# A change to a kernel

A Trainium2 kernel in raw Bass. Each change is traced through the code before it is run; then its result is given, and at the end why.

## The inputs

The reference program's inputs, by name, type and shape:

~~~text
x: float32 [32, 56, 56, 256]
L0_conv_dw_kernel: float32 [3, 3, 1, 256]
L0_conv_dw_bias: float32 [256]
L0_conv_pw_kernel: float32 [1, 1, 256, 256]
L0_conv_pw_bias: float32 [256]
L0_conv_gamma: float32 [256]
L0_conv_beta: float32 [256]
L0_conv_moving_mean: float32 [256]
L0_conv_moving_var: float32 [256]
L1_conv_w1: float32 [512, 512]
L1_conv_b1: float32 [512]
L1_conv_w2: float32 [512]
L1_conv_b2: float32 []
L1_conv_w_y: float32 [256]
~~~

## The kernel

This version passes the check below. Parts that the changes do not touch are left out, as marked.

~~~python
import numpy as np
from contextlib import ExitStack
import concourse.bass as bass
from concourse import mybir
B, H, W, C = 32, 56, 56, 256
HID = 512
P = 128
CK = C // P
NB = 16
HALVES = B // NB
WI = P // NB
T = W // WI
COLS = W * NB
PADX = 2
RROW = (W + 2 * PADX) * NB
# ... lines 16 to 30 stand in the diff
OUT_OF_RANGE = B * H * W
def ring_point(r, i):
    if i < 0 or i >= max(1, 8 * r):
        return None
# ... lines 35 to 43 left out
        for level in range(STAGE_LEVELS * s, STAGE_LEVELS * (s + 1)):
            seq += [(level, g) for g in range(GROUPS - 1 - s, -1, -1)]
    return seq
def shape_tables():
# ... lines 48 to 52 left out
    coef = np.zeros((P, TILES * WIN), np.float32)
    wrap = np.zeros((P, LEVELS // BODY_LEVELS), np.float32)
    img = np.arange(B)
    for c, (level, g) in enumerate(tile_sequence()):
        for q in range(Q):
            r = RINGS - Q + 1 - Q * g + q
            rows = slice(B * q, B * (q + 1))
# ... lines 60 to 63 left out
            t = level + 1
            at = ring_point(r, t) if r >= 1 and g < GROUPS else None
            if at is None:
                continue
            y, x = at
            near = [where[p] for p in ((y - 1, x), (y + 1, x), (y, x - 1), (y, x + 1)) if p in where]
            before = [p for p in near if p < (r, t)]
# ... lines 71 to 83 stand in the diff
        side[:, j] = 1.0 / np.where(wi == edge, inner - 1, inner)
# ... lines 85 to 93 stand in the diff
            return ctx.enter_context(nc.sbuf_tensor(name, shape, dt))
        def sem(name):
            return ctx.enter_context(nc.semaphore(name))
        x_tok = sb("x_tok", [P, X_SLOTS, T * C])
        relu_rows = sb("relu_rows", [P, R_SLOTS, CK, RROW])
        dw_rows = sb("dw_rows", [P, D_SLOTS, CK, DROW])
        nsum = sb("nsum", [P, N_SLOTS, CK, COLS])
        gn_out = sb("gn_out", [P, O_SLOTS, T, 2 * C])
        ident = sb("ident", [P, P])
# ... lines 103 to 110 stand in the diff
        b2_col = sb("b2_col", [P, 1])
        side_sb = sb("side_sb", [P, 4])
        bias_rows = sb("bias_rows", [P, C + HID], bf16)
# ... lines 114 to 124 stand in the diff
        assert TILES * WIN + GROUPS * HIST * 2 <= R_SLOTS * CK * RROW
        dd = dw_rows[:, :, :, :].rearrange("p a b c -> p (a b c)")
        row_sb = dd[0:1, 0:TILES * Q].bitcast(i32)
        oo = gn_out[:, :, :, :].rearrange("p a b c -> p (a b c)")
        def part(n, k, size):
            at = part.at
# ... lines 131 to 142 stand in the diff
        o = 9 * C
        w1b = su[:, o:o + CK * HID].rearrange("p (k n) -> p k n", k=CK); o += CK * HID
        pw_t = su[:, o:o + CK * C].rearrange("p (k n) -> p k n", k=CK); o += CK * C
        dwb_b = su[:, o:o + CK * P].rearrange("p (k n) -> p k n", k=CK); o += CK * P
        cst_b = su[:, o:o + CK * P].rearrange("p (k n) -> p k n", k=CK); o += CK * P
# ... lines 148 to 153 stand in the diff
        psum = ctx.enter_context(nc.psum_tensor("psum", [P, 8, 512], f32))
        x_ps = psum[:, 0:2, :].rearrange("p a n -> p (a n)")
        cv_ps = psum[:, 2:4, :]
        CH = COLS // 2
        x_in = [sem(f"x_in{i}") for i in range(X_SLOTS)]
        wts_in = sem("wts_in")
        setup_pe, setup_v, setup_a, setup_p = sem("setup_pe"), sem("setup_v"), sem("setup_a"), sem("setup_p")
        x_transposed = sem("x_transposed")
        row_ready = sem("row_ready")
        centre_ready = sem("centre_ready")
        centre_read = sem("centre_read")
        conv_step = sem("conv_step")
        dw_ready = sem("dw_ready")
        nsum_ready = sem("nsum_ready")
        gn_ready = sem("gn_ready")
        gn_copied = sem("gn_copied")
# ... lines 170 to 190 stand in the diff
        out_rows = out.rearrange("b h w c -> (b h w) c")
        N_W = 17
        def row_steps(eng, step):
            with eng.Fori(0, HALVES) as h:
                for k in range(UNROLL):
                    step(h, k, k)
                with eng.Fori(1, H // UNROLL) as j:
                    for k in range(UNROLL):
                        step(h, j * UNROLL + k, UNROLL + k)
                for k in range(H, LAST_STEP + 1):
                    step(h, k, k)
        def levels(eng, tile):
            c0 = 1
# ... lines 204 to 217 stand in the diff
            bc = lambda a, n: a.partition_broadcast(P)
            loads = [
                (gam, bc(gamma, C)), (bet, bc(beta, C)), (mme, bc(mmean, C)), (mva, bc(mvar, C)),
# ... lines 221 to 227 stand in the diff
            for dst, src in loads:
                sp.dma_start(dst, src).then_inc(wts_in, 16)
            for k in range(CK):
                sp.dma_start(taps[:, k, :], dwk.rearrange("a b o (k p) -> k p (a b o)", p=P)[k],
                             allow_slow_non_contiguous=True).then_inc(wts_in, 16)
            sp.dma_start(dwb_c, dwb.rearrange("(k p) -> p k", p=P),
                         allow_slow_non_contiguous=True).then_inc(wts_in, 16)
            sp.wait_ge(setup_pe, 7)
            def step(h, k, kk):
                if kk < H:
# ... lines 238 to 245 stand in the diff
                             ).then_inc(stored[zz % O_SLOTS], 16)
            with sp.Fori(0, HALVES) as h:
                for k in range(UNROLL):
                    step(h, k, k)
                with sp.Fori(1, H // UNROLL) as j:
                    for k in range(UNROLL):
                        step(h, j * UNROLL + k, UNROLL + k)
                for k in range(H, LAST_STEP + 3):
                    step(h, k, k)
            for i in range(O_SLOTS):
                sp.wait_ge(stored[i], 16 + 16 * HALVES * (H // O_SLOTS))
            sp.dma_start(row_sb, load_row).then_inc(tabs_in, 16)
# ... lines 258 to 275 stand in the diff
            pool.memset(relu_rows[:, :, :, :], 0.0)
            pool.memset(dw_rows[:, :, :, :], 0.0)
            pool.memset(s_col[:, :], 0.0).then_inc(setup_p, 1)
            pool.wait_ge(setup_p, 2)
            pool.affine_select(out=ident[:, :], in_=ident[:, :], compare_op=ALU.not_equal, fill=1.0,
                               base=0, pattern=[[-1, P]], channel_multiplier=1).then_inc(setup_p, 1)
            for i in range(O_SLOTS):
# ... lines 283 to 313 stand in the diff
                act.sem_inc(stored[i], 16)
# ... lines 315 to 380 stand in the diff
            def link(ins):
                done[0] += 1
                ins.then_inc(setup_v, 1)
                dve.wait_ge(setup_v, done[0])
            dve.wait_ge(wts_in, 16 * (N_W + 1))
            link(dve.tensor_scalar(t0, mva, EPS, None, ALU.add))
# ... lines 387 to 408 left out
            link(dve.tensor_tensor(cst, cst, psum[:, 0, 0:C], ALU.add))
            assert done[0] == SETUP_CST
            dve.wait_ge(setup_pe, 2)
            link(dve.tensor_copy(pw_t[:, 0, :], psum[:, 1, 0:C]))
            link(dve.tensor_copy(pw_t[:, 1, :], psum[:, 1, C:2 * C]))
            link(dve.tensor_copy(cst_b, psum[:, 2, 0:C].rearrange("p (k n) -> p k n", k=CK)))
# ... lines 415 to 422 stand in the diff
            link(dve.tensor_copy(brow[:, 0:C], cst))
            link(dve.tensor_tensor(brow[:, C:C + HID], b1_r, psum[:, 7, :], ALU.add))
            for i, p in enumerate((0, 32, 64)):
                link(dve.tensor_copy(bias_rows[p:p + 1, :], brow[p:p + 1, :]))
                if i < 2:
                    for p2 in (0, 32, 64)[i + 1:]:
                        link(dve.tensor_copy(bias_rows[p2:p2 + 1, :], brow[p2:p2 + 1, :]))
                        link(dve.tensor_tensor(brow2[p2:p2 + 1, :], brow[p2:p2 + 1, :],
                                               bias_rows[p2:p2 + 1, :], ALU.subtract))
                        link(dve.tensor_copy(brow[p2:p2 + 1, :], brow2[p2:p2 + 1, :]))
            assert done[0] == SETUP_V
            dve.sem_inc(dw_ready, 1)
# ... lines 435 to 488 stand in the diff
                    step(h, k, k)
                first = half_ops(UNROLL)
                body = half_ops(2 * UNROLL) - first
                with dve.Fori(1, H // UNROLL) as j:
                    ops["n"] = h * HALF_OPS + (first - body) + j * body
                    for k in range(UNROLL):
                        step(h, j * UNROLL + k, UNROLL + k)
                ops["n"] = h * HALF_OPS + half_ops(H)
                for k in range(H, LAST_STEP + 1):
# ... lines 498 to 560 stand in the diff
            for k in range(CK):
                last = pe.matmul(psum[:, 0, 0:C], dwb_b[:, k, :], pw[:, k, :], start=k == 0, stop=k == CK - 1)
            last.then_inc(setup_pe, 1)
            pe.wait_ge(setup_v, SETUP_CST)
            for k in range(CK):
                for m in range(CK):
                    pe.transpose(psum[:, 1, C * m + P * k:C * m + P * (k + 1)], pw[:, k, P * m:P * (m + 1)], ident[:, :])
            for k in range(CK):
                pe.transpose(psum[:, 2, P * k:P * (k + 1)], cst[:, P * k:P * (k + 1)], ident[:, :])
                last = pe.transpose(psum[:, 2, C + P * k:C + P * (k + 1)], wy_row[:, P * k:P * (k + 1)], ident[:, :])
            last.then_inc(setup_pe, 1)
            pe.wait_ge(setup_v, SETUP_T)
            for k in range(CK):
                for m in range(CK):
                    last = pe.matmul(psum[:, 4 + k, :], pw_t[:, m, P * k:P * (k + 1)], w1b[:, m, :],
                                     start=m == 0, stop=m == CK - 1)
            last.then_inc(setup_pe, 1)
            for bank, lhs in ((6, wy_b), (7, cst_b)):
                for m in range(CK):
                    last = pe.matmul(psum[:, bank, :], lhs[:, m, :], w1b[:, m, :], start=m == 0, stop=m == CK - 1)
                last.then_inc(setup_pe, 1)
            pe.wait_ge(setup_v, SETUP_V)
# ... lines 583 to 589 stand in the diff
                pe.wait_ge(row_ready, 1 + h * (2 * H) + 2 * k + c)
                for t in range(T):
                    last = pe.transpose(x_ps[:, P * t:P * (t + 1)],
                                        x_tok[:, kk % X_SLOTS, t * C + c * P:t * C + (c + 1) * P], ident[:, :])
                last.then_inc(x_transposed, 1)
            def centre_taps(h, y, yy, c):
                pe.wait_ge(row_ready, 1 + h * (2 * H) + 2 * y + 2)
                pe.wait_ge(centre_read, 1 + h * (2 * H) + 2 * y + c)
                for half in range(2):
                    for kx in range(3):
                        at = 2 * kx * NB + half * CH
                        last = pe.matmul(cv_ps[:, half, 0:CH], diag[:, c, kx, :],
                                         relu_rows[:, yy % R_SLOTS, c, at:at + CH], start=kx == 0, stop=kx == 2)
                last.then_inc(centre_ready, 1)
            def to_tokens(h, z, zz, i):
                if i == 0:
                    pe.wait_ge(nsum_ready, h * H + z + 1)
                pe.wait_ge(gn_copied, 1 + h * (4 * H) + (4 * z + i - 1 if zz or i else 0))
                for t in range(2 * i, min(2 * i + 2, T)):
                    bank = 4 + 2 * (i % 2) + t % 2
                    pe.matmul(psum[:, bank, 0:C], pick[:, :], bias_rows[:, 0:C], start=True, stop=False)
                    for c in range(CK):
                        pe.matmul(psum[:, bank, 0:C], dw_rows[:, zz % D_SLOTS, c, NB + P * t:NB + P * (t + 1)],
                                  pw[:, c, :], start=False, stop=c == CK - 1)
                    for c in range(CK):
                        last = pe.transpose(psum[:, bank, C + P * c:C + P * (c + 1)],
# ... lines 616 to 676 stand in the diff
           "L1_conv_w1", "L1_conv_b1", "L1_conv_w2", "L1_conv_b2", "L1_conv_w_y"]
def kernel(**inputs):
    import concourse.bacc as bacc
# ... lines 680 to 685 left out
    for n, a in named:
        arrays[n] = a
        aps.append(nc.dram_tensor(n, a.shape, mybir.dt.from_np(a.dtype), kind="ExternalInput").ap())
# ... lines 689 to 693 left out
~~~

## The check

Each version is built for the chip and then run in the instruction-level simulator with its race detector on. The run must end, and the outputs must be finite and agree with the reference within bounds. A version can fail by a data race, a semaphore race, a deadlock, NaN or inf, wrong values, a read of memory that it has not written, or a refusal by the build. The simulator fills memory that was never written with NaN and refuses most reads of bytes that still belong to an earlier tile.

## Change 1, to the kernel above

~~~diff
--- before.py
+++ after.py
@@ -16,15 +16,17 @@
 DROW = (W + 2) * NB
 R_SLOTS, D_SLOTS, X_SLOTS, N_SLOTS, O_SLOTS = 8, 4, 2, 2, 2
 UNROLL = 8
-LAST_STEP = H + 4
+LAST_STEP = H + 5
 EPS = 1e-3
 RINGS = H // 2
 Q = P // B
 GROUPS = RINGS // Q
 LEVELS = 8 * RINGS
 STAGE_LEVELS = LEVELS // GROUPS
-BODY_LEVELS = 4
+BODY_LEVELS = 8
+U_SLOTS, TILE_SLOTS, OUT_SLOTS, AHEAD = 4, 8, 4, 2
 TILES = 1 + sum(STAGE_LEVELS * (GROUPS - s) for s in range(GROUPS))
+WRAP_LEVEL = 6
 WIN = 13
 PAD = 7
 HIST = PAD + LEVELS + 1
@@ -71,13 +73,14 @@
             for r2, i2 in before:
                 if t == 8 * r - 1 and i2 == 0:
                     assert before.count((r, 0)) == 1 and before.count((r - 1, 0)) == 1
-                    assert level % BODY_LEVELS == 2 and g == GROUPS - 1 - level // STAGE_LEVELS
+                    assert level % BODY_LEVELS == WRAP_LEVEL and g == GROUPS - 1 - level // STAGE_LEVELS
                     wrap[rows, level // BODY_LEVELS] = 1.0 / len(near)
                     continue
                 d = t - i2
                 assert (r2 == r and d == 1) or (r2 == r - 1 and 1 <= d <= 7)
                 col = WIN - 2 if r2 == r else WIN - 1 - 2 * (d - 1)
-                coef[rows, c * WIN + col] = 1.0 / len(near)
+                n = GROUPS - level // STAGE_LEVELS
+                coef[rows, (c - n + 1 + 2 * g) * WIN + col] = 1.0 / len(near)
     side = np.zeros((P, 4), np.float32)
     wi = np.arange(P) // NB
     for j, (edge, inner) in enumerate(((0, 4), (WI - 1, 4), (0, 3), (WI - 1, 3))):
@@ -85,9 +88,11 @@
     return load_row, store_row, coef, wrap, side
 def build(nc, x, dwk, dwb, pwk, pwb, gamma, beta, mmean, mvar, w1, b1, w2, b2, wy,
           load_row, store_row, coef, wrap, side, scratch, out):
-    f32, bf16, i32 = mybir.dt.float32, mybir.dt.bfloat16, mybir.dt.int32
+    f32, f32r = mybir.dt.float32, mybir.dt.float32r
+    bf16, i32 = mybir.dt.bfloat16, mybir.dt.int32
     ALU = mybir.AluOpType
     ACT = mybir.ActivationFunctionType
+    AX = mybir.AxisListType
     ctx = ExitStack()
     with ctx:
         def sb(name, shape, dt=f32):
@@ -103,8 +108,10 @@
         pw = sb("pw", [P, CK, C])
         taps = sb("taps", [P, CK, 9])
         diag = sb("diag", [P, CK, 3, P])
-        w1_g = sb("w1_g", [P, CK, HID])
-        w1_n = sb("w1_n", [P, CK, HID])
+        w1_hi = sb("w1_hi", [P, 2 * CK, HID], f32r)
+        w1_lo = sb("w1_lo", [P, 2 * CK, HID], f32r)
+        u_hi = sb("u_hi", [P, U_SLOTS, 2 * C], f32r)
+        u_lo = sb("u_lo", [P, U_SLOTS, 2 * C], f32r)
         v_row = sb("v_row", [P, HID])
         w2_row = sb("w2_row", [P, HID])
         wy_row = sb("wy_row", [P, C])
@@ -114,11 +121,11 @@
         pick = sb("pick", [P, P], bf16)
         store_idx = sb("store_idx", [P, TILES], i32)
         s_col = sb("s_col", [P, GROUPS])
-        y_col = sb("y_col", [P, 2])
+        y_lvl = sb("y_lvl", [P, 2, GROUPS + 1])
         wrap_tmp = sb("wrap_tmp", [P, 1])
-        win_tmp = sb("win_tmp", [P, WIN])
+        win_tmp = sb("win_tmp", [P, GROUPS, WIN])
         wrap_sb = sb("wrap_sb", [P, LEVELS // BODY_LEVELS])
-        idx_col = sb("idx_col", [P, 4], i32)
+        idx_col = sb("idx_col", [P, OUT_SLOTS], i32)
         rr = relu_rows[:, :, :, :].rearrange("p a b c -> p (a b c)")
         coef_sb = rr[:, 0:TILES * WIN]
         hist = rr[:, TILES * WIN:TILES * WIN + GROUPS * HIST * 2].rearrange("p (g n) -> p g n", g=GROUPS)
@@ -131,12 +138,11 @@
             part.at += k * size
             return oo[:, at:at + k * size].rearrange("p (k n) -> p k n", k=k)
         part.at = 0
-        x_tile = part("x_tile", 4, 2 * C)
-        u_t = part("u_t", 2, 2 * C)
+        x_tile = part("x_tile", TILE_SLOTS, 2 * C)
         pre_s = part("pre_s", 2, HID)
         th = part("th", 2, HID)
-        o_tile = part("o_tile", 4, C)
-        prod = part("prod", 1, HID)
+        o_tile = part("o_tile", OUT_SLOTS, C)
+        prod = x_tok[:, 0, 0:HID]
         assert part.at <= O_SLOTS * T * 2 * C
         su = gn_out[:, :, :, :].rearrange("p a b c -> p (a b c)")
         gam, bet, mme, mva, pwb_r, inv, cst, t0, t1 = (su[:, C * i:C * (i + 1)] for i in range(9))
@@ -148,6 +154,7 @@
         wy_b = su[:, o:o + CK * P].rearrange("p (k n) -> p k n", k=CK); o += CK * P
         b1_r = su[:, o:o + HID]; o += HID
         dwb_c = su[:, o:o + CK]; o += CK
+        w1a = su[:, o:o + CK * HID].rearrange("p (k n) -> p k n", k=CK); o += CK * HID
         brow = x_tok[:, 0, 0:C + HID]
         brow2 = x_tok[:, 0, C + HID:2 * (C + HID)]
         assert o <= O_SLOTS * T * 2 * C
@@ -170,21 +177,23 @@
         stored = [sem(f"stored{i}") for i in range(O_SLOTS)]
         tabs_in = sem("tabs_in")
         hist_zero = sem("hist_zero")
-        tile_in = [sem(f"tile_in{i}") for i in range(4)]
+        tile_in = [sem(f"tile_in{i}") for i in range(TILE_SLOTS)]
         u_ready = sem("u_ready")
-        ut_ready = sem("ut_ready")
+        hi_ready = sem("hi_ready")
+        lo_ready = sem("lo_ready")
         pre_ready = sem("pre_ready")
         pres_ready = sem("pres_ready")
         th_ready = sem("th_ready")
         y_ready = sem("y_ready")
         hist_ready = sem("hist_ready")
+        win_ready = sem("win_ready")
         s_ready = sem("s_ready")
         wrap_step = sem("wrap_step")
         out_ready = sem("out_ready")
         idx_ready = sem("idx_ready")
         out_stored = sem("out_stored")
         pool_gate = sem("pool_gate")
-        tile_out = [sem(f"tile_out{i}") for i in range(4)]
+        tile_out = [sem(f"tile_out{i}") for i in range(OUT_SLOTS)]
         x_v = x.rearrange("b h (w t) c -> h b w (t c)", t=T)
         sc_rows = scratch.rearrange("h w b t n -> (h w b t) n")
         sc_v = scratch.rearrange("h w (b a) t n -> h (w b) a (t n)", a=HALVES)
@@ -204,14 +213,20 @@
             for s in range(GROUPS):
                 n = GROUPS - s
                 iters = STAGE_LEVELS // BODY_LEVELS
-                with eng.Fori(0, iters) as it:
+                def body(it):
                     for l in range(BODY_LEVELS):
                         for j in range(n):
-                            k = l * n + j
-                            tile(c0 + k + it * (BODY_LEVELS * n), c0 + k,
-                                 (c0 + k) // 4 + it * n, s * STAGE_LEVELS + it * BODY_LEVELS + l,
-                                 n, j, l, s * iters + it)
+                            cc = c0 + l * n + j
+                            tile(cc + it * (BODY_LEVELS * n), cc, it,
+                                 s * STAGE_LEVELS + it * BODY_LEVELS + l, n, j, l, s * iters + it)
+                last_stage = s == GROUPS - 1
+                with eng.Fori(0, iters - last_stage) as it:
+                    body(it)
+                if last_stage:
+                    body(iters - 1)
                 c0 += STAGE_LEVELS * n
+        def times(cc, it, n, slots):
+            return cc // slots + it * (BODY_LEVELS * n // slots)
         block = ctx.enter_context(nc.Block())
         @block.sync
         def _(sp):
@@ -221,7 +236,7 @@
                 (pwb_r, bc(pwb, C)), (wy_row[:, :], bc(wy, C)), (w2_row[:, :], bc(w2, HID)),
                 (b1_r, bc(b1, HID)), (b2_col[:, :], bc(b2, 1)),
                 (pw[:, :, :], pwk.rearrange("a b (k p) n -> p (a b k) n", p=P)),
-                (w1_g[:, :, :], w1[0:C, :].rearrange("(k p) n -> p k n", p=P)),
+                (w1a, w1[0:C, :].rearrange("(k p) n -> p k n", p=P)),
                 (w1b, w1[C:2 * C, :].rearrange("(k p) n -> p k n", p=P)),
                 (side_sb[:, :], side), (store_idx[:, :], store_row), (wrap_sb[:, :], wrap),
             ]
@@ -238,8 +253,8 @@
                     sp.wait_ge(x_transposed, 1 + h * (2 * H) + (2 * k - 2 if kk >= 2 else 0))
                     sp.dma_start(x_tok[:, kk % X_SLOTS, :],
                                  x_v[k, bass.ds(h, NB, HALVES), :, :]).then_inc(x_in[kk % X_SLOTS], 16)
-                if kk >= 7:
-                    store(h, k - 7, kk - 7)
+                if kk >= 8:
+                    store(h, k - 8, kk - 8)
             def store(h, z, zz):
                 sp.wait_ge(gn_copied, 1 + h * (4 * H) + 4 * z + 4)
                 sp.dma_start(sc_v[z, :, h, :], gn_out[:, zz % O_SLOTS, :, :].rearrange("p t n -> p (t n)")
@@ -258,18 +273,18 @@
             sp.dma_start(coef_sb, coef).then_inc(tabs_in, 16)
             sp.wait_ge(tabs_in, 32)
             regs = [sp.alloc_register(f"row{q}") for q in range(Q)]
-            def load(c, cc, per_slot, *_):
+            def load(c, cc, *_):
                 sp.load(regs, row_sb[0:1, bass.ds(c * Q, Q)])
                 sp.wait_ge(out_ready, c + 1)
                 for q in range(Q):
                     row = sp.snap(regs[q], min_val=0, max_val=(H * WI - 1) * B * T + T - 1)
-                    sp.dma_start(x_tile[B * q:B * (q + 1), cc % 4, :],
-                                 sc_rows[bass.ds(row, B, T), :]).then_inc(tile_in[cc % 4], 16)
-            load(0, 0, 0)
+                    sp.dma_start(x_tile[B * q:B * (q + 1), cc % TILE_SLOTS, :],
+                                 sc_rows[bass.ds(row, B, T), :]).then_inc(tile_in[cc % TILE_SLOTS], 16)
+            load(0, 0)
             levels(sp, load)
         @block.gpsimd
         def _(pool):
-            pool.sem_inc(out_stored, 4)
+            pool.sem_inc(out_stored, OUT_SLOTS)
             pool.memset(ident[:, :], 0.0).then_inc(setup_p, 1)
             pool.memset(pick[:, :], 0.0)
             pool.memset(bias_rows[:, :], 0.0)
@@ -283,31 +298,30 @@
                 pool.wait_ge(stored[i], 16 + 16 * HALVES * (H // O_SLOTS))
             pool.memset(hist, 0.0).then_inc(hist_zero, 1)
             pool.wait_ge(wts_in, 16 * (N_W + 1))
-            def store(c, cc, per_slot, *_):
+            def store(c, cc, it, level, n, *_):
+                slot = cc % OUT_SLOTS
                 pool.wait_ge(out_stored, c + 1)
                 pool.sem_inc(pool_gate, 1)
-                pool.tensor_copy(idx_col[:, cc % 4:cc % 4 + 1], store_idx[:, bass.ds(c, 1)]).then_inc(idx_ready, 1)
+                pool.tensor_copy(idx_col[:, slot:slot + 1], store_idx[:, bass.ds(c, 1)]).then_inc(idx_ready, 1)
                 pool.wait_ge(idx_ready, c + 1)
                 pool.sem_inc(pool_gate, 1)
-                pool.wait_ge(out_ready, 4 + c + 1)
+                pool.wait_ge(out_ready, TILE_SLOTS + c + 1)
                 pool.sem_inc(pool_gate, 1)
-                pool.indirect_dma_start(out_rows, bass.IndirectOffsetOnAxis(idx_col[:, cc % 4:cc % 4 + 1], 0),
-                                        o_tile[:, cc % 4, :], None, bounds_check=OUT_OF_RANGE - 1,
-                                        oob_is_err=False).then_inc(tile_out[cc % 4], 16)
+                pool.indirect_dma_start(out_rows, bass.IndirectOffsetOnAxis(idx_col[:, slot:slot + 1], 0),
+                                        o_tile[:, slot, :], None, bounds_check=OUT_OF_RANGE - 1,
+                                        oob_is_err=False).then_inc(tile_out[slot], 16)
                 if cc:
-                    before = per_slot if cc % 4 else per_slot - 1
-                    pool.wait_ge(tile_out[(cc - 1) % 4], 16 * (before + 1))
+                    pool.wait_ge(tile_out[(cc - 1) % OUT_SLOTS], 16 * (times(cc - 1, it, n, OUT_SLOTS) + 1))
                     pool.sem_inc(out_stored, 1)
-            store(0, 0, 0)
+            store(0, 0, 0, 0, 0)
             levels(pool, store)
-            for i in range(4):
-                pool.wait_ge(tile_out[i], 16 * len(range(i, TILES, 4)))
+            for i in range(OUT_SLOTS):
+                pool.wait_ge(tile_out[i], 16 * len(range(i, TILES, OUT_SLOTS)))
         @block.scalar
         def _(act):
             act.wait_ge(setup_v, 1)
             act.activation(t1, t0, ACT.Sqrt).then_inc(setup_a, 1)
             act.sem_inc(row_ready, 1)
-            act.sem_inc(ut_ready, 2)
             act.sem_inc(th_ready, 2)
             act.sem_inc(gn_copied, 1)
             for i in range(O_SLOTS):
@@ -315,66 +329,58 @@
             act.wait_ge(setup_p, 3)
             act.wait_ge(setup_pe, 7)
             act.wait_ge(setup_v, SETUP_V)
+            def relu(h, k, kk, c):
+                act.wait_ge(x_transposed, 1 + h * (2 * H) + 2 * k + c + 1)
+                if c == 0:
+                    act.wait_ge(dw_ready, 1 + h * H + (k - 5 if kk >= 6 else 0))
+                act.activation(relu_rows[:, kk % R_SLOTS, c, PADX * NB:PADX * NB + COLS].rearrange(
+                                   "p (w t b) -> p t b w", t=T, b=NB),
+                               x_ps[:, 0:COLS].rearrange("p (t b w) -> p t b w", b=NB, w=WI),
+                               ACT.Relu).then_inc(row_ready, 1)
+            def copy_out(h, z, zz, i):
+                edge = zz in (0, H - 1)
+                tiles = range(2 * i, min(2 * i + 2, T))
+                act.wait_ge(gn_ready, 1 + h * (4 * H) + 4 * z + i + 1)
+                if i == 0:
+                    act.wait_ge(stored[zz % O_SLOTS], 16 + h * (8 * H) + 8 * (z - zz % 2))
+                bank = 4 + 2 * (i % 2)
+                act.activation(gn_out[:, zz % O_SLOTS, tiles[0]:tiles[-1] + 1, 0:C],
+                               psum[:, bank:bank + len(tiles), 0:C], ACT.Copy)
+                inner = [t for t in tiles if t not in (0, T - 1)]
+                for t in tiles:
+                    if t in (0, T - 1):
+                        col = (2 if edge else 0) + (t == T - 1)
+                        last = act.activation(gn_out[:, zz % O_SLOTS, t, C:2 * C],
+                                              psum[:, bank + t % 2, C:2 * C], ACT.Copy,
+                                              scale=side_sb[:, col:col + 1])
+                if inner:
+                    b0 = bank + inner[0] % 2
+                    last = act.activation(gn_out[:, zz % O_SLOTS, inner[0]:inner[-1] + 1, C:2 * C],
+                                          psum[:, b0:b0 + len(inner), C:2 * C], ACT.Copy,
+                                          scale=1.0 / (3 if edge else 4))
+                last.then_inc(gn_copied, 1)
             def step(h, k, kk):
-                if kk < H:
-                    for c in range(CK):
-                        act.wait_ge(x_transposed, 1 + h * (2 * H) + 2 * k + c + 1)
-                        if c == 0:
-                            act.wait_ge(dw_ready, 1 + h * H + (k - 5 if kk >= 6 else 0))
-                        act.activation(relu_rows[:, kk % R_SLOTS, c, PADX * NB:PADX * NB + COLS].rearrange(
-                                           "p (w t b) -> p t b w", t=T, b=NB),
-                                       x_ps[:, 0:COLS].rearrange("p (t b w) -> p t b w", b=NB, w=WI),
-                                       ACT.Relu).then_inc(row_ready, 1)
-                z, zz = k - 5, kk - 5
-                if 0 <= zz < H:
-                    edge = zz in (0, H - 1)
-                    for i in range(4):
-                        tiles = range(2 * i, min(2 * i + 2, T))
-                        act.wait_ge(gn_ready, 1 + h * (4 * H) + 4 * z + i + 1)
-                        if i == 0:
-                            act.wait_ge(stored[zz % O_SLOTS], 16 + h * (8 * H) + 8 * (z - zz % 2))
-                        bank = 4 + 2 * (i % 2)
-                        act.activation(gn_out[:, zz % O_SLOTS, tiles[0]:tiles[-1] + 1, 0:C],
-                                       psum[:, bank:bank + len(tiles), 0:C], ACT.Copy)
-                        inner = [t for t in tiles if t not in (0, T - 1)]
-                        for t in tiles:
-                            if t in (0, T - 1):
-                                col = (2 if edge else 0) + (t == T - 1)
-                                last = act.activation(gn_out[:, zz % O_SLOTS, t, C:2 * C],
-                                                      psum[:, bank + t % 2, C:2 * C], ACT.Copy,
-                                                      scale=side_sb[:, col:col + 1])
-                        if inner:
-                            b0 = bank + inner[0] % 2
-                            last = act.activation(gn_out[:, zz % O_SLOTS, inner[0]:inner[-1] + 1, C:2 * C],
-                                                  psum[:, b0:b0 + len(inner), C:2 * C], ACT.Copy,
-                                                  scale=1.0 / (3 if edge else 4))
-                        last.then_inc(gn_copied, 1)
+                for c in range(CK):
+                    if kk < H:
+                        relu(h, k, kk, c)
+                    if 0 <= kk - 6 < H:
+                        copy_out(h, k - 6, kk - 6, 2 * c)
+                        copy_out(h, k - 6, kk - 6, 2 * c + 1)
             row_steps(act, step)
-            def copy_u(c, cc):
+            def high_part(c, cc):
                 act.wait_ge(u_ready, c + 1)
                 act.wait_ge(pre_ready, c + 1)
-                act.activation(u_t[:, cc % 2, :], psum[:, cc % 2, :], ACT.Copy).then_inc(ut_ready, 1)
-            def tile(c, cc, *_, ahead=2):
-                if ahead:
-                    copy_u(c + ahead, cc + ahead)
+                act.activation(u_hi[:, cc % U_SLOTS, :], psum[:, cc % 4, :], ACT.Copy).then_inc(hi_ready, 1)
+            def tile(c, cc, *_):
+                if not isinstance(c, int) or c + AHEAD < TILES:
+                    high_part(c + AHEAD, cc + AHEAD)
                 act.wait_ge(pres_ready, 4 + c + 1)
                 act.wait_ge(y_ready, c + 1)
                 act.activation(th[:, cc % 2, :], pre_s[:, cc % 2, :], ACT.Tanh).then_inc(th_ready, 1)
-            copy_u(0, 0)
-            copy_u(1, 1)
+            for c in range(AHEAD):
+                high_part(c, c)
             tile(0, 0)
-            c0 = 1
-            for s in range(GROUPS):
-                n = GROUPS - s
-                per, iters = BODY_LEVELS * n, STAGE_LEVELS // BODY_LEVELS
-                last_stage = s == GROUPS - 1
-                with act.Fori(0, iters - last_stage) as it:
-                    for k in range(per):
-                        tile(c0 + k + it * per, c0 + k)
-                if last_stage:
-                    for k in range(TILES - per, TILES):
-                        tile(k, k, ahead=2 if k + 2 < TILES else 0)
-                c0 += STAGE_LEVELS * n
+            levels(act, tile)
         @block.vector
         def _(dve):
             done = [0]
@@ -415,8 +421,10 @@
             link(dve.tensor_copy(wy_b, psum[:, 2, C:2 * C].rearrange("p (k n) -> p k n", k=CK)))
             assert done[0] == SETUP_T
             dve.wait_ge(setup_pe, 3)
-            for k in range(CK):
-                link(dve.tensor_copy(w1_n[:, k, :], psum[:, 4 + k, :]))
+            for k in range(2 * CK):
+                w = w1a[:, k, :] if k < CK else psum[:, 2 + k, :]
+                link(dve.tensor_copy(w1_hi[:, k, :], w))
+                link(dve.tensor_tensor(w1_lo[:, k, :], w, w1_hi[:, k, :].bitcast(f32), ALU.subtract))
             dve.wait_ge(setup_pe, 4)
             link(dve.tensor_copy(v_row[:, :], psum[:, 6, :]))
             dve.wait_ge(setup_pe, 5)
@@ -435,54 +443,72 @@
             dve.sem_inc(centre_read, 1)
             dve.sem_inc(pres_ready, 4)
             dve.sem_inc(y_ready, 2)
-            dve.sem_inc(s_ready, GROUPS)
-            dve.sem_inc(out_ready, 4)
+            dve.sem_inc(s_ready, 1)
+            dve.sem_inc(lo_ready, 4)
+            dve.sem_inc(out_ready, TILE_SLOTS)
             ops = {"n": 0}
             HALF_OPS = half_ops()
             def chain(ins):
                 ops["n"] = ops["n"] + 1
                 ins.then_inc(conv_step, 1)
                 return ops["n"]
+            def conv_chain(h, y, yy, c):
+                dst = dw_rows[:, yy % D_SLOTS, c, NB:NB + COLS]
+                steps = []
+                for ky in (0, 2):
+                    if not 0 <= yy + 2 * (ky - 1) < H:
+                        continue
+                    for kx in range(3):
+                        src = relu_rows[:, (yy + 2 * (ky - 1)) % R_SLOTS, c, 2 * kx * NB:2 * kx * NB + COLS]
+                        w = taps[:, c, 3 * ky + kx:3 * ky + kx + 1]
+                        steps.append((src, w))
+                def one(i, src, w):
+                    if i == 0:
+                        dve.wait_ge(centre_ready, h * (2 * H) + 2 * y + c + 1)
+                        return dve.scalar_tensor_tensor(
+                            out=dst.rearrange("p (a n) -> p a n", a=2),
+                            in0=src.rearrange("p (a n) -> p a n", a=2), scalar=w,
+                            in1=cv_ps[:, :, 0:CH], op0=ALU.mult, op1=ALU.add)
+                    return dve.scalar_tensor_tensor(out=dst, in0=src, scalar=w, in1=dst, op0=ALU.mult, op1=ALU.add)
+                for i, (src, w) in enumerate(steps):
+                    n = chain(one(i, src, w))
+                    yield
+                    dve.wait_ge(conv_step, n)
+                    if i == 0:
+                        dve.sem_inc(centre_read, 1)
+            def sum_chain(h, z, zz):
+                dst = nsum[:, zz % N_SLOTS, :, :]
+                dve.wait_ge(gn_ready, 1 + h * (4 * H) + (4 * (z - 1) if zz >= 2 else 0))
+                mid = dw_rows[:, zz % D_SLOTS, :, :]
+                n = chain(dve.tensor_tensor(dst, mid[:, :, 0:COLS], mid[:, :, 2 * NB:2 * NB + COLS], ALU.add))
+                for dz in (-1, 1):
+                    if 0 <= zz + dz < H:
+                        yield
+                        dve.wait_ge(conv_step, n)
+                        n = chain(dve.tensor_tensor(dst, dst, dw_rows[:, (zz + dz) % D_SLOTS, :, NB:NB + COLS], ALU.add))
+                yield
+                dve.wait_ge(conv_step, n)
+                dve.sem_inc(nsum_ready, 1)
             def step(h, k, kk):
-                y, yy = k - 3, kk - 3
+                y, yy, z, zz = k - 3, kk - 3, k - 5, kk - 5
+                first, second = [], []
                 if 0 <= yy < H:
-                    kys = [ky for ky in (0, 2) if 0 <= yy + 2 * (ky - 1) < H]
-                    for c in range(CK):
-                        dst = dw_rows[:, yy % D_SLOTS, c, NB:NB + COLS]
-                        def src(ky, kx):
-                            r = (yy + 2 * (ky - 1)) % R_SLOTS
-                            return relu_rows[:, r, c, 2 * kx * NB:2 * kx * NB + COLS]
-                        rows = [(ky, kx) for ky in kys for kx in range(3)]
-                        for i, (ky, kx) in enumerate(rows):
-                            w = taps[:, c, 3 * ky + kx:3 * ky + kx + 1]
-                            if i == 0:
-                                dve.wait_ge(centre_ready, h * (2 * H) + 2 * y + c + 1)
-                                if c == 0:
-                                    dve.wait_ge(row_ready, 1 + h * (2 * H) + (2 * y + 6 if yy + 2 < H else 2 * H))
-                                    dve.wait_ge(gn_ready, 1 + h * (4 * H) + (4 * (y - 3) if yy >= 4 else 0))
-                                n = chain(dve.scalar_tensor_tensor(
-                                    out=dst.rearrange("p (a n) -> p a n", a=2),
-                                    in0=src(ky, kx).rearrange("p (a n) -> p a n", a=2), scalar=w,
-                                    in1=cv_ps[:, :, 0:CH], op0=ALU.mult, op1=ALU.add))
-                                dve.wait_ge(conv_step, n)
-                                dve.sem_inc(centre_read, 1)
-                            else:
-                                n = chain(dve.scalar_tensor_tensor(out=dst, in0=src(ky, kx), scalar=w, in1=dst,
-                                                                   op0=ALU.mult, op1=ALU.add))
-                                dve.wait_ge(conv_step, n)
+                    dve.wait_ge(row_ready, 1 + h * (2 * H) + (2 * y + 6 if yy + 2 < H else 2 * H))
+                    dve.wait_ge(gn_ready, 1 + h * (4 * H) + (4 * (y - 3) if yy >= 4 else 0))
+                    first.append(conv_chain(h, y, yy, 0))
+                if 0 <= zz < H:
+                    second.append(sum_chain(h, z, zz))
+                if 0 <= yy < H:
+                    second.append(conv_chain(h, y, yy, 1))
+                while first or second:
+                    for queue in (first, second):
+                        while queue:
+                            if next(queue[0], queue) is queue:
+                                queue.pop(0)
+                                continue
+                            break
+                if 0 <= yy < H:
                     dve.sem_inc(dw_ready, 1)
-                z, zz = k - 4, kk - 4
-                if 0 <= zz < H:
-                    dst = nsum[:, zz % N_SLOTS, :, :]
-                    dve.wait_ge(gn_ready, 1 + h * (4 * H) + (4 * (z - 1) if zz >= 2 else 0))
-                    mid = dw_rows[:, zz % D_SLOTS, :, :]
-                    last = dve.tensor_tensor(dst, mid[:, :, 0:COLS], mid[:, :, 2 * NB:2 * NB + COLS], ALU.add)
-                    for dz in (-1, 1):
-                        if 0 <= zz + dz < H:
-                            dve.wait_ge(conv_step, chain(last))
-                            last = dve.tensor_tensor(dst, dst, dw_rows[:, (zz + dz) % D_SLOTS, :, NB:NB + COLS], ALU.add)
-                    dve.wait_ge(conv_step, chain(last))
-                    dve.sem_inc(nsum_ready, 1)
             with dve.Fori(0, HALVES) as h:
                 ops["n"] = h * HALF_OPS
                 for k in range(UNROLL):
@@ -498,63 +524,81 @@
                     step(h, k, k)
             dve.wait_ge(tabs_in, 32)
             dve.wait_ge(hist_zero, 1)
-            def add_s(c, cc, n, j):
-                dve.wait_ge(pre_ready, 2 + c + 1)
+            def low_part(c, cc):
+                dve.wait_ge(hi_ready, c + 1)
+                slot = cc % U_SLOTS
+                dve.tensor_tensor(u_lo[:, slot, :], psum[:, cc % 4, :], u_hi[:, slot, :].bitcast(f32),
+                                  ALU.subtract).then_inc(lo_ready, 1)
+            def add_s(c, cc, level, g):
+                dve.wait_ge(pre_ready, 4 + c + 1)
                 dve.wait_ge(th_ready, c + 1)
-                dve.wait_ge(s_ready, GROUPS + c - n)
-                g = n - 1 - j
+                dve.wait_ge(s_ready, level + 1)
                 dve.scalar_tensor_tensor(out=pre_s[:, cc % 2, :], in0=v_row[:, :], scalar=s_col[:, g:g + 1],
                                          in1=psum[:, 4 + cc % 4, :], op0=ALU.mult,
                                          op1=ALU.add).then_inc(pres_ready, 1)
-            def finish(c, cc, per_slot, level, n, j, l, body):
-                g = n - 1 - j if n else GROUPS
-                y = y_col[:, cc % 2:cc % 2 + 1]
+            def dot(c, cc, y):
                 dve.wait_ge(th_ready, 2 + c + 1)
-                dve.tensor_tensor_reduce(out=prod[:, 0, :], in0=th[:, cc % 2, :], in1=w2_row[:, :], scale=1.0,
+                dve.tensor_tensor_reduce(out=prod, in0=th[:, cc % 2, :], in1=w2_row[:, :], scale=1.0,
                                          scalar=b2_col[:, 0:1], op0=ALU.mult, op1=ALU.add,
                                          accum_out=y).then_inc(y_ready, 1)
+            def finish(c, cc, y):
+                dve.wait_ge(y_ready, 2 + c + 1)
+                dve.wait_ge(out_stored, c + 1)
+                dve.scalar_tensor_tensor(out=o_tile[:, cc % OUT_SLOTS, :], in0=wy_row[:, :], scalar=y,
+                                         in1=x_tile[:, cc % TILE_SLOTS, 0:C], op0=ALU.mult,
+                                         op1=ALU.add).then_inc(out_ready, 1)
+            def next_s(c, level, n, l, body, ys):
                 dve.wait_ge(y_ready, 2 + c + 1)
                 own = (level + PAD) * 2
-                inner = own + 1
-                if n:
-                    dve.tensor_copy(hist[:, g, bass.ds(own, 1)], y)
-                    for q in range(1, Q):
-                        last = dve.tensor_copy(hist[B * q:B * (q + 1), g, bass.ds(inner, 1)],
-                                               y_col[B * (q - 1):B * q, cc % 2:cc % 2 + 1])
-                if g > 0:
-                    last = dve.tensor_copy(hist[0:B, g - 1, bass.ds(inner, 1)],
-                                           y_col[B * (Q - 1):P, cc % 2:cc % 2 + 1])
+                dve.tensor_copy(hist[:, 0:n, bass.ds(own, 1)], ys[:, 0:n].rearrange("p (g o) -> p g o", o=1))
+                for q in range(Q):
+                    src = ys[B * ((q - 1) % Q):B * ((q - 1) % Q + 1), (q == 0):n]
+                    if q or n > 1:
+                        last = dve.tensor_copy(hist[B * q:B * (q + 1), 0:n - (q == 0), bass.ds(own + 1, 1)],
+                                               src.rearrange("p (g o) -> p g o", o=1))
                 last.then_inc(hist_ready, 1)
-                if n:
-                    dve.wait_ge(hist_ready, c + 1)
-                    dve.scalar_tensor_tensor(out=win_tmp[:, :], in0=hist[:, g, bass.ds(level * 2 + 3, WIN)],
-                                             scalar=1.0, in1=coef_sb[:, bass.ds(c * WIN, WIN)], op0=ALU.mult,
-                                             op1=ALU.mult, accum_out=s_col[:, g:g + 1]).then_inc(s_ready, 1)
-                    if l == 2 and j == 0:
-                        dve.wait_ge(s_ready, GROUPS + c)
-                        dve.tensor_tensor(wrap_tmp[:, :], hist[:, g, 2 * PAD:2 * PAD + 1],
-                                          hist[:, g, 2 * PAD + 1:2 * PAD + 2], ALU.add).then_inc(wrap_step, 1)
-                        dve.wait_ge(wrap_step, 2 * body + 1)
-                        dve.scalar_tensor_tensor(out=s_col[:, g:g + 1], in0=wrap_tmp[:, :],
-                                                 scalar=wrap_sb[:, bass.ds(body, 1)], in1=s_col[:, g:g + 1],
-                                                 op0=ALU.mult, op1=ALU.add).then_inc(wrap_step, 1)
-                        dve.wait_ge(wrap_step, 2 * body + 2)
-                dve.wait_ge(out_stored, c + 1)
-                dve.scalar_tensor_tensor(out=o_tile[:, cc % 4, :], in0=wy_row[:, :], scalar=y,
-                                         in1=x_tile[:, cc % 4, 0:C], op0=ALU.mult,
-                                         op1=ALU.add).then_inc(out_ready, 1)
-            add_s(0, 0, 1, 0)
-            finish(0, 0, 0, 0, 0, 0, 0, 0)
-            waiting = []
-            def tile(*a):
-                c, cc, per_slot, level, n, j, l, body = a
-                add_s(c, cc, n, j)
+                dve.wait_ge(hist_ready, level + 2)
+                first = c - (n - 1)
+                dve.tensor_tensor(win_tmp[:, 0:n, :], hist[:, 0:n, bass.ds(level * 2 + 3, WIN)],
+                                  coef_sb[:, bass.ds(first * WIN, n * WIN)].rearrange("p (g w) -> p g w", g=n),
+                                  ALU.mult).then_inc(win_ready, 1)
+                dve.wait_ge(win_ready, level + 1)
+                dve.tensor_reduce(s_col[:, 0:n], win_tmp[:, 0:n, :], axis=AX.X, op=ALU.add).then_inc(s_ready, 1)
+                if l == WRAP_LEVEL:
+                    g = n - 1
+                    dve.tensor_tensor(wrap_tmp[:, :], hist[:, g, 2 * PAD:2 * PAD + 1],
+                                      hist[:, g, 2 * PAD + 1:2 * PAD + 2], ALU.add).then_inc(wrap_step, 1)
+                    dve.wait_ge(s_ready, level + 2)
+                    dve.wait_ge(wrap_step, 2 * body + 1)
+                    dve.scalar_tensor_tensor(out=s_col[:, g:g + 1], in0=wrap_tmp[:, :],
+                                             scalar=wrap_sb[:, bass.ds(body, 1)], in1=s_col[:, g:g + 1],
+                                             op0=ALU.mult, op1=ALU.add).then_inc(wrap_step, 1)
+                    dve.wait_ge(wrap_step, 2 * body + 2)
+            def y_of(level, g):
+                return y_lvl[:, level % 2, g:g + 1]
+            for c in range(AHEAD):
+                low_part(c, c)
+            centre_y = y_of(1, GROUPS)
+            add_s(0, 0, 0, 0)
+            low_part(AHEAD, AHEAD)
+            dot(0, 0, centre_y)
+            dve.wait_ge(y_ready, 2 + 1)
+            dve.tensor_copy(hist[0:B, GROUPS - 1, 2 * PAD + 1:2 * PAD + 2],
+                            y_lvl[B * (Q - 1):P, 1, GROUPS:GROUPS + 1]).then_inc(hist_ready, 1)
+            before = [centre_y]
+            def tile(c, cc, it, level, n, j, l, body):
+                g = n - 1 - j
+                add_s(c, cc, level, g)
+                if not isinstance(c, int) or c + AHEAD < TILES:
+                    low_part(c + AHEAD, cc + AHEAD)
                 if j:
-                    finish(*waiting.pop())
-                waiting.append(a)
+                    dot(c - 1, cc - 1, y_of(l, g + 1))
+                finish(c - 1, cc - 1, y_of(l, g + 1) if j else y_of(l - 1, 0))
                 if j == n - 1:
-                    finish(*waiting.pop())
+                    dot(c, cc, y_of(l, 0))
+                    next_s(c, level, n, l, body, y_lvl[:, l % 2, 0:GROUPS])
             levels(dve, tile)
+            finish(TILES - 1, TILES - 1, y_of(BODY_LEVELS - 1, 0))
         @block.tensor
         def _(pe):
             pe.wait_ge(setup_v, SETUP_DIAG)
@@ -583,7 +627,7 @@
             pe.sem_inc(setup_pe, 2)
             pe.sem_inc(x_transposed, 1)
             pe.sem_inc(gn_ready, 1)
-            pe.sem_inc(pre_ready, 2)
+            pe.sem_inc(pre_ready, 4)
             def transpose_row(h, k, kk, c):
                 if c == 0:
                     pe.wait_ge(x_in[kk % X_SLOTS], h * (8 * H) + 8 * (k - kk % 2) + 16)
@@ -616,61 +660,56 @@
                                             nsum[:, zz % N_SLOTS, c, P * t:P * (t + 1)], ident[:, :])
                 last.then_inc(gn_ready, 1)
             def step(h, k, kk):
-                y, yy, z, zz = k - 3, kk - 3, k - 5, kk - 5
+                y, yy, z, zz = k - 3, kk - 3, k - 6, kk - 6
                 for c in range(CK):
-                    if 0 <= yy < H:
-                        centre_taps(h, y, yy, c)
+                    if 0 <= yy < H and c == 0:
+                        centre_taps(h, y, yy, 0)
                     if kk < H:
                         transpose_row(h, k, kk, c)
+                    if 0 <= yy < H and c == 0:
+                        centre_taps(h, y, yy, 1)
                     if 0 <= zz < H:
                         to_tokens(h, z, zz, 2 * c)
                         to_tokens(h, z, zz, 2 * c + 1)
             row_steps(pe, step)
-            def transpose_tile(c, cc, per_slot):
-                pe.wait_ge(tile_in[cc % 4], 16 * Q * (per_slot + 1))
-                pe.wait_ge(ut_ready, c + 1)
+            def transpose_tile(c, cc, it, n):
+                slot = cc % TILE_SLOTS
+                pe.wait_ge(tile_in[slot], 16 * Q * (times(cc, it, n, TILE_SLOTS) + 1))
+                pe.wait_ge(lo_ready, c + 1)
                 for k in range(4):
-                    last = pe.transpose(psum[:, cc % 2, P * k:P * (k + 1)], x_tile[:, cc % 4, P * k:P * (k + 1)], ident[:, :])
+                    last = pe.transpose(psum[:, cc % 4, P * k:P * (k + 1)], x_tile[:, slot, P * k:P * (k + 1)], ident[:, :])
                 last.then_inc(u_ready, 1)
             def hidden(c, cc):
-                pe.wait_ge(ut_ready, 2 + c + 1)
+                pe.wait_ge(lo_ready, 4 + c + 1)
                 pe.wait_ge(pres_ready, c + 1)
                 bank = psum[:, 4 + cc % 4, :]
                 pe.matmul(bank, pick[:, :], bias_rows[:, C:C + HID], start=True, stop=False)
-                for k in range(4):
-                    w = (w1_g if k < CK else w1_n)[:, k % CK, :]
-                    last = pe.matmul(bank, u_t[:, cc % 2, P * k:P * (k + 1)], w, start=False, stop=k == 3)
+                for k in range(2 * CK):
+                    hi = u_hi[:, cc % U_SLOTS, P * k:P * (k + 1)]
+                    lo = u_lo[:, cc % U_SLOTS, P * k:P * (k + 1)]
+                    pe.matmul(bank, hi, w1_hi[:, k, :], start=False, stop=False)
+                    pe.matmul(bank, hi, w1_lo[:, k, :], start=False, stop=False)
+                    last = pe.matmul(bank, lo, w1_hi[:, k, :], start=False, stop=k == 2 * CK - 1)
                 last.then_inc(pre_ready, 1)
-            transpose_tile(0, 0, 0)
-            transpose_tile(1, 1, 0)
-            hidden(0, 0)
-            c0 = 1
-            for s in range(GROUPS):
-                n = GROUPS - s
-                per, iters = BODY_LEVELS * n, STAGE_LEVELS // BODY_LEVELS
-                last_stage = s == GROUPS - 1
-                with pe.Fori(0, iters - last_stage) as it:
-                    for k in range(per):
-                        cc = c0 + k
-                        transpose_tile(cc + 1 + it * per, cc + 1, (cc + 1) // 4 + it * n)
-                        hidden(cc + it * per, cc)
-                if last_stage:
-                    for cc in range(TILES - per, TILES):
-                        if cc + 1 < TILES:
-                            transpose_tile(cc + 1, cc + 1, (cc + 1) // 4)
-                        hidden(cc, cc)
-                c0 += STAGE_LEVELS * n
+            def tile(c, cc, it, level, n, *_):
+                if not isinstance(c, int) or c + AHEAD < TILES:
+                    transpose_tile(c + AHEAD, cc + AHEAD, it, n)
+                hidden(c, cc)
+            for c in range(AHEAD):
+                transpose_tile(c, c, 0, 0)
+            tile(0, 0, 0, 0, 0)
+            levels(pe, tile)
 SETUP_DIAG = 1 + 6 + CK + 3 + 1 + CK + 3
 SETUP_CST = SETUP_DIAG + 3 * CK + 1
 SETUP_T = SETUP_CST + 4
-SETUP_V = SETUP_T + CK + 1 + 2 + (1 + 6) + (1 + 3) + 1
+SETUP_V = SETUP_T + 4 * CK + 1 + 2 + (1 + 6) + (1 + 3) + 1
 def half_ops(steps=LAST_STEP + 1):
     n = 0
     for k in range(steps):
         if 0 <= k - 3 < H:
             n += CK * 3 * sum(0 <= k - 3 + d < H for d in (-2, 2))
-        if 0 <= k - 4 < H:
-            n += 1 + sum(0 <= k - 4 + d < H for d in (-1, 1))
+        if 0 <= k - 5 < H:
+            n += 1 + sum(0 <= k - 5 + d < H for d in (-1, 1))
     return n
 _INPUTS = ["x", "L0_conv_dw_kernel", "L0_conv_dw_bias", "L0_conv_pw_kernel", "L0_conv_pw_bias",
            "L0_conv_gamma", "L0_conv_beta", "L0_conv_moving_mean", "L0_conv_moving_var",
~~~

### Trace

1. The hunks, in order.
 - Constants: LAST_STEP = 61, BODY_LEVELS = 8, U_SLOTS 4, TILE_SLOTS 8, OUT_SLOTS 4, AHEAD 2, WRAP_LEVEL 6.
 - Tables: `coef` columns are reordered within a level.
 - SBUF: w1_hi/w1_lo/u_hi/u_lo in f32r, y_lvl, a wider win_tmp; `prod` moves to x_tok, `w1a` to the setup area.
 - Semaphores: tile_in ×8, hi_ready, lo_ready, win_ready; ut_ready goes.
 - `levels`: the last body is peeled; `times` is new.
 - sp: stores lag 8. pool: slot names. act: relu and copy_out interleaved, then high_part.
 - dve: hi/lo split, interleaved chains, per-level next_s.
 - pe: reordered conv step, four u banks, three matmuls per k.
 - SETUP_V and half_ops change.

2. Constants. H=56, RINGS=28, Q=4, GROUPS=7, LEVELS=224, STAGE_LEVELS=32, iters=4. TILES = 1+32·28 = 897. The wrap point has t=8r-1, level=8r-2, so level%8=6, which fits WRAP_LEVEL. For g = n-1 in stage s, r = 29-4g-4+q = 25-4g+q; with g=6-s, r=1+4s+q. Level 8r-2 runs from 32s+6 to 32s+30, all inside stage s. The second assert holds.

3. Coef columns. For stage s, g goes from n-1 down, so c = first+(n-1-g). Then c-n+1+2g = first+g, so column first+g holds group g. next_s is called at j=n-1 with c the level's last tile, so `first = c - (n-1)` matches.

4. SBUF growth. w1_hi+w1_lo: 2·4·512·4 = 16384 B; u_hi+u_lo: 2·4·512·4 = 16384 B; the two removed w1 tensors free 8192 B. Net about +24.6 KB plus small items. Named large tensors: COLS=896, RROW=960, DROW=928, T=7. x_tok 2·1792·4=14336; relu_rows 8·2·960·4=61440; dw_rows 4·2·928·4=29696; nsum 2·2·896·4=14336; gn_out 2·7·512·4=28672; ident 512; pw 2048; taps 72; diag 3072; w1 16384; u 16384; v, w2, wy 5120; bias_rows 1536; pick 256; store_idx 3588; side, s_col, y_lvl, win_tmp (364), wrap (112) under 700. Sum: 14336+61440=75776; 105472; 119808; 148480; 153200 with ident/pw/taps/diag (5704 → 154184); 186952 with w1 and u; 192072; 193864; 197452; about 198200. Usable per the Trainium skill's SBUF page is about 208 KiB = 212992. It fits by more than 14 KB.

5. gn_out sub-areas: 7168 floats. x_tile 8·512=4096, pre_s 1024, th 1024, o_tile 1024: 7168 exactly, so `part.at <= 7168` holds. Setup area: 2304+1024 (w1b)+512+256+256+256(wy_b)+512+2+1024 = 6146; the first nine are 9C=2304. It fits 7168. `prod` in x_tok[0] follows the conv phase, whose x_tok readers (PE transposes) precede; dve's gn_ready and dw chain follow row_ready. brow lay there in setup only.

6. Does dw store area clash: row_sb is dd[0:1, 0:3588] of 7424. coef: 897·13=11661, hist 7·HIST·2 with HIST=232 gives 3248, total 14909 ≤ 15360. Closed.

7. DVE setup counts. The loop over 4 k's makes 2 links each: 8 = 4·CK. Old count CK; the rest unchanged. psum[:, 2+k] for k=2,3 gives banks 4,5, as before. w1a arrives in wts_in; N_W's list entry is replaced in place. Setup_pe 3 guards banks 4,5. Each f32r write rounds, and w1_lo subtracts the rounded value; the link waits on the first.

8. Conv steps, PE against ACT. ACT relu for step kk, c needs x_transposed 1+2k+c+1. PE step order: centre_taps(c=0), transpose(c=0), centre_taps(c=1), transpose_tokens 0,1, transpose(c=1), tokens 2,3. centre_taps(y=k-3,c=1) needs row_ready ≥ 1+2y+2 = 2k-3, i.e. row k-3 done, and centre_read ≥ 1+2y+1. The latter needs DVE's first op for c=0 of row y, which needs row_ready 1+2y+6 = 2k+1 = rows up to y+2=k-1. ACT has done rows to k-1 in step k-1. No cycle with row k. transpose_row k, c waits row_ready 1+2k+c: c=1 needs relu(k,0), which needs x_transposed 2k+2, signalled by transpose(k,0) before. relu(k,0) also waits dw_ready 1+(k-5), i.e. rows through k-6 finished; R_SLOTS 8: slot of k-8, whose last reader is row k-6 (y+2... reads y-2=k-8). Right. DVE row k-6 is done in DVE step k-3.

9. Tokens z=k-6: nsum_ready z+1 from DVE step z+5=k-1. DVE step k-1 does sum of z and conv of y=k-4; its conv c=1 needs centre_ready from PE step k-1. Done before. ACT copy_out(k-6, 0,1) after relu(k,0); PE tokens i waits gn_copied 1+4z+i-1, so i=1 needs copy_out i=0 ... banks 4+2(i%2): i reuses i-2's banks, waits through i-2's copy (count 1+4z+i-1 means i-1 copies of this row done, indices 0..i-2). Right. ACT at relu(k,1) needs transpose(k,1), which follows tokens 0,1 on PE; token 1 waits copy of i=-1, prior row. No cycle. Tokens 2 waits copy 0, issued by ACT between the relus. relu(k,1) precedes copies 2,3; transposes precede too. Closed.

10. Ring buffers. Conv writes dw slot y%4 over row y-4, whose readers are sums for y-3 and below and token matmuls of z=y-4. Step wait: gn_ready 1+4(y-3) → tokens through row y-4 finished on PE. In step k, y=k-3: tokens y-4=k-7, done in PE step k-1. Sum z=k-5=y-2 reads rows y-3, y-2, y-1: slots distinct from y's. Sum y-3 ran the previous step with its waits. nsum slot z%2: waits gn 4(z-1), tokens z-2=k-7. Closed. Sum of z=k-5 needs dw row z+1=k-4, complete in step k-1. At half boundary h, constants reset with 4H·h; sums at zz<2 wait for all of the prior half. Step range: zz tokens to 55 at k=61 = LAST_STEP. Sp store k-8 to 63 = LAST_STEP+2, range LAST_STEP+3. Store waits gn_copied for row k-8; x DMA for row k at step k waits x_transposed 2k-2. ACT's stored wait for z=k-6 needs the store of row k-8, sp step k. Sp step k waits only transposes of row k-2 and copies of row k-8. No cycle.

11. `for kk<UNROLL` boundaries: k in loop uses kk=8..15 with `0<=kk-6<H`, interior. kk%8 consistent; edge zz=0 at kk=6 in the prologue, zz=1 at kk=7. DVE sum zz at kk=8 is 3; interior. wait `kk>=6`, `zz>=2`, `yy>=4` at kk 7: interior afterwards. half_ops: kk≥8 bodies: conv 12 + sum 3 per step; half_ops(16)-half_ops(8) = 8·15. Yet the chain order interleaves: conv_step increments from a single DVE queue; `dve.wait_ge(conv_step, n)` for an older n while a later op is in flight. A wait n met by later completions: DVE is strict FIFO per the skill, and every increment comes from this engine in order. The pairing: first yields after issue; next resume waits n1, then issues n1+2; so two in flight at most. Increment from one in-order engine, no other source.

12. Interleave dependency: does conv c=1 run beside the sum? Second queue starts with sum, then conv c=1; conv c=1 begins in the same turn once sum finishes. `next(queue[0], queue) is queue` pops an exhausted one and `continue`s to the next. conv c=0 in `first` writes dw[y, 0]; conv c=1 waits centre_ready 2y+2, needing centre_read 1+2y+1, incremented after op 0 of c=0 resumes. Sum has 3 pieces, so conv c=0 has resumed by then; with yy=0,1 no sum yet: `first` op0 issued, then second: conv c=1 op0 waits centre_ready 2, before the DVE resumes conv c=0 to do `sem_inc(centre_read, 1)`.

13. Test that for yy=0, kk=3: zz=-2, so second = [conv_chain c=1]. Round one: first: conv c=0: wait centre_ready 1, issue op 0, yield. `next` returns None, break. Then second: conv c=1 generator: `dve.wait_ge(centre_ready, 2)` is emitted inside one(0) before its yield. On PE, centre_taps(0,0,c=1) needs centre_read ≥ 1+0+1 = 2. The DVE initial increment gives 1; the second comes from conv c=0's resumption, emitted in round two, after the blocked wait.14. Could that wait pass anyway? centre_read is raised only by `dve.sem_inc(centre_read, 1)` at start and by that `if i == 0` line. centre_ready is raised only by `last.then_inc(centre_ready, 1)` and its wait carries no offset: the PE, ACT, DVE and Pool start-up increments printed do not include it. So centre_ready stands at 1 after c=0. PE sits at `pe.wait_ge(centre_read, 1 + ... + 2*y + c)` = 2 with the count 1. DVE sits at `wait_ge(centre_ready, 2)`. The before version incremented centre_read straight after op 0 of c=0, ahead of any c=1 wait. This corrects step 8, which took that increment as already given.

15. Does it also hold in later steps? With sums present (kk≥5, zz≥0), conv c=1 starts two or more turns after op 0, so centre_read has risen. The hole is kk=3 and kk=4 only, but kk=3 is met first, in the first half, on every schedule.

16. Remaining places, briefly. Banks in the tile phase: u tiles use cc%4 (0-3), hidden uses 4+cc%4. pre_ready starts at 4 and add_s waits 4+c+1. lo_ready starts at 4: transpose c waits c+1, i.e. low_part(c-4). high_part(c) waits pre_ready c+1, i.e. hidden(c-4). These are consistent. `times` with n=7: 56 tiles per body, divisible by 8 and 4.

17. Weighing: the space sum, slot rings and table order close. The wait cycle at DVE step kk=3 is certain and comes before any output: PE waits for centre_read 2, DVE for centre_ready 2, and ACT, sp and Pool then stall behind them. The forecast is that the run hangs in the first rows of the convolution.

Verdict before the run: it deadlocks (chance of passing: 4 in 100).

### Result

The version deadlocked.

~~~text
DeadlockException: Deadlock detected!
simulate(): machine quiescent with 31 timeline(s) still parked — deadlock:
  Core 0: PE waits for DVE, DVE waits for PE.
  The program has branches, so an instruction said to be still to come may never run.
  Core 0: PE is stuck at I-24670 (Matmult, kernel.py:645): centre_read (Sem110) is 1 and must be >= 2. DVE I-16715 (EventSemaphore, just before kernel.py:472) would add 1, but comes 2 instructions after I-16709, where DVE is stuck; 31 more instructions 
~~~

## Trying a fix

Steps 13 and 14 found it: PE's `centre_read` is 1, needing 2; DVE's I-16715 would add 1, behind I-16709. The message is cut. Channel 1 must queue behind channel 0 when no sum runs. Separately, `finish(0)` reads `y_of(-1, 0)`, not `centre_y`: share that column.

~~~diff
--- before.py
+++ after.py
@@ -500,5 +500,5 @@
                     second.append(sum_chain(h, z, zz))
                 if 0 <= yy < H:
-                    second.append(conv_chain(h, y, yy, 1))
+                    (second or first).append(conv_chain(h, y, yy, 1))
                 while first or second:
                     for queue in (first, second):
@@ -579,5 +579,5 @@
             for c in range(AHEAD):
                 low_part(c, c)
-            centre_y = y_of(1, GROUPS)
+            centre_y = y_of(1, 0)
             add_s(0, 0, 0, 0)
             low_part(AHEAD, AHEAD)
@@ -585,5 +585,5 @@
             dve.wait_ge(y_ready, 2 + 1)
             dve.tensor_copy(hist[0:B, GROUPS - 1, 2 * PAD + 1:2 * PAD + 2],
-                            y_lvl[B * (Q - 1):P, 1, GROUPS:GROUPS + 1]).then_inc(hist_ready, 1)
+                            y_lvl[B * (Q - 1):P, 1, 0:1]).then_inc(hist_ready, 1)
             before = [centre_y]
             def tile(c, cc, it, level, n, j, l, body):
~~~

At kk 3 and 4 channel 1 now starts after channel 0 has raised `centre_read`; later steps keep their interleaving, and `half_ops` counts the same operations. Tile 0 now writes the column that tile 1's `finish` reads, and level 1 overwrites it only afterwards. No space or semaphore total changes. The remaining risk is a fault in the tile phase, never reached before: the float32r parts, or a same-engine hazard that the detector reports. Chance of passing: 77 in 100.

The patched version passed the check.

The run confirms that both edits together pass; they were not run on a chip, and the `centre_y` edit was not tested alone. The wait cycle is cured. At kk 3 and 4 all three operations of channel 0 now precede channel 1, although only the first one has to, so the overlap of the two chains is given up there. Leaving channel 1 in `second` and issuing channel 0's first operation before the `while` loop would keep it, because the loop's first turn then raises `centre_read` before channel 1 waits.

## Why change 1 failed

The rule comes from the code: each engine passes its own waits in order, so an increment that the partner needs before it can signal must stand ahead of the wait for that signal. The earlier kernel raised `centre_read` straight after the first op's `conv_step` wait, before any c=1 wait. A chip would hang too. For tile 0, a carried value must lie where the loop body's first pass reads it.

The trace in hindsight. Steps 13 and 14 decided it and hold; step 15 rightly bounds the hole to kk 3 and 4. Step 8 stops at DVE's first op for c=0 and takes the increment behind it as given, so its "No cycle with row k" does not clear the c=1 wait (step 14 corrects this). False: step 4, "153200 with ident/pw/taps/diag": 148480+5704 is 154184, as its own bracket says. Step 9, "i=1 needs copy_out i=0": the wait is 1+4z, the previous row's copies, as it says later. Step 12, "Sum has 3 pieces": two at zz=0 and 55.

The first result settles the wait cycle and leaves the later parts unrun. The trace missed one place there: `finish(0)`, called from tile 1, reads `y_of(-1, 0)`, column 0 of slot 1, while `centre_y` was written to column GROUPS. No printed line writes column 0 earlier. The patched version moves `centre_y` there and passes; the old column was not run with the wait cycle mended, so no run shows that fault by itself. The pass bears out the rest of the tile phase, which the trace took briefly in step 16.

To carry over. When straight code becomes interleaved generators, list for each early step, where one chain is absent, which increment now falls behind another chain's wait, and whether the engine being waited for needs that increment. When work is carried from one loop pass to the next, check also where the first pass finds its value.
